# A change to a kernel

A Trainium2 kernel in Tile for eight cores. Each change is traced through the code before it is run; then its result is given, and at the end why.

## The inputs

From the reference program:

~~~python
kernel_name = 'mk_prb_d1_jaxref_r4_6976b7'
~~~

The reference program's inputs, by name, type and shape, before any split over the cores:

~~~text
L0_attn_x: bfloat16 [4, 2048, 256]
L0_attn_Wq: bfloat16 [256, 1024]
L0_attn_Wk: bfloat16 [256, 1024]
L0_attn_Wv: bfloat16 [256, 512]
L0_attn_conv_q: bfloat16 [1024, 4]
L0_attn_conv_k: bfloat16 [1024, 4]
L0_attn_conv_v: bfloat16 [512, 4]
L0_attn_Wb: bfloat16 [256, 8]
L0_attn_Wa: bfloat16 [256, 8]
L0_attn_A_log: bfloat16 [8]
L0_attn_dt_bias: bfloat16 [8]
L0_attn_Wg: bfloat16 [256, 512]
L0_attn_norm_w: bfloat16 [64]
L0_attn_Wo: bfloat16 [512, 256]
L0_ffn_Wg: bfloat16 [256, 8]
L0_ffn_W1: bfloat16 [8, 256, 512]
L0_ffn_b1: bfloat16 [8, 512]
L0_ffn_W2: bfloat16 [8, 512, 256]
L0_ffn_b2: bfloat16 [8, 256]
~~~

## The kernel

This version passes the check below.

~~~python
import concourse.bass as bass
import concourse.tile as tile
from concourse import mybir
from concourse.kernels.custom_comms.mesh import tile_mesh_allgather_device
F32 = mybir.dt.float32
BF16 = mybir.dt.bfloat16
F16 = mybir.dt.float16
I32 = mybir.dt.int32
AF = mybir.ActivationFunctionType
OP = mybir.AluOpType
AX = mybir.AxisListType
P = 128
NT = 16
NG = 4
H = 4
DV = 64
E = 4
LEVELS = (2, 4, 8, 16, 32, 64)
def input_shard_spec():
    b = ("core_a", "core_b")
    return {
        "L0_attn_x": (b, None, None),
        "L0_attn_Wq": (None, "hbm"),
        "L0_attn_Wk": (None, "hbm"),
        "L0_attn_Wv": (None, "hbm"),
        "L0_attn_conv_q": ("hbm", None),
        "L0_attn_conv_k": ("hbm", None),
        "L0_attn_conv_v": ("hbm", None),
        "L0_attn_Wb": (None, "hbm"),
        "L0_attn_Wa": (None, "hbm"),
        "L0_attn_A_log": ("hbm",),
        "L0_attn_dt_bias": ("hbm",),
        "L0_attn_Wg": (None, "hbm"),
        "L0_attn_Wo": ("hbm", None),
        "L0_ffn_W1": ("hbm", None, None),
        "L0_ffn_b1": ("hbm", None),
        "L0_ffn_W2": ("hbm", None, None),
        "L0_ffn_b2": ("hbm", None),
    }
def bc(ap, axis, n):
    a = ap.unsqueeze(axis)
    shape = list(a.shape)
    shape[axis] = n
    return a.to_broadcast(shape)
def kernel(tc, ins, outs):
    nc = tc.nc
    ins = {k: v[tuple(slice(None) for _ in v.shape)] for k, v in ins.items()}
    out = outs[0]
    V, S, G, PE = nc.vector, nc.scalar, nc.gpsimd, nc.tensor
    x_d = ins["L0_attn_x"]
    pid = V.partition_id()
    hoff = V.snap((pid % 2) * E)
    from contextlib import ExitStack
    with ExitStack() as st:
        cst = st.enter_context(tc.sbuf_pool(name="cst", bufs=1))
        wk = st.enter_context(tc.sbuf_pool(name="wk", bufs=2))
        ps = st.enter_context(tc.psum_pool(name="ps", bufs=1))
        late = st.enter_context(tc.sbuf_pool(name="late", bufs=1))
        wsrc_cm = tc.sbuf_pool(name="wsrc", bufs=1)
        wsrc = wsrc_cm.__enter__()
        setup_cm = tc.sbuf_pool(name="setup", bufs=1)
        su = setup_cm.__enter__()
        def psum(tag, shape, dt=F32, bufs=2):
            return ps.tile(shape, dt, name=tag, tag=tag, bufs=bufs)
        x_sb = cst.tile([P, NT, 256], BF16, name="x_sb")
        xr = x_d[0].rearrange("(n p) d -> p n d", p=P)
        for g in range(NG):
            (nc.sync if g % 2 == 0 else nc.scalar).dma_start(
                out=x_sb[:, 4 * g:4 * g + 4, :], in_=xr[:, 4 * g:4 * g + 4, :])
        def load_conv(nm):
            nc.scalar.dma_start(out=wraw[nm][:], in_=ins["L0_attn_W" + nm].rearrange("(k p) c -> p k c", p=P))
            nc.scalar.dma_start(out=cwb[nm][:], in_=ins["L0_attn_conv_" + nm].partition_broadcast(P))
        wsm = cst.tile([P, 2, 16], BF16, name="wsm")
        for i, (nm, c0, c1) in enumerate((("L0_ffn_Wg", 0, 8), ("L0_attn_Wb", 8, 12), ("L0_attn_Wa", 12, 16))):
            nc.sync.dma_start(out=wsm[:, :, c0:c1], in_=ins[nm].rearrange("(k p) c -> p k c", p=P))
        dtb = cst.tile([P, H], BF16, name="dtb")
        nc.sync.dma_start(out=dtb[:], in_=ins["L0_attn_dt_bias"].partition_broadcast(P))
        alog = cst.tile([P, H], BF16, name="alog")
        nc.sync.dma_start(out=alog[:], in_=ins["L0_attn_A_log"].partition_broadcast(P))
        wraw, cwb = {}, {}
        for nm, n, tg in (("k", 512, "b"), ("v", 256, "s"), ("q", 512, "b")):
            wraw[nm] = wsrc.tile([P, 2, n], BF16, name="wraw" + nm, tag="wraw" + tg)
            cwb[nm] = wsrc.tile([P, n, 4], BF16, name="cwb" + nm, tag="cwb" + tg)
        load_conv("k")
        load_conv("v")
        wg = cst.tile([P, 2, 256], BF16, name="wg")
        nc.sync.dma_start(out=wg[:], in_=ins["L0_attn_Wg"].rearrange("(k p) c -> p k c", p=P))
        wo_raw = su.tile([P, 2, 256], BF16, name="wo_raw")
        nc.sync.dma_start(out=wo_raw[:], in_=ins["L0_attn_Wo"].rearrange("(k p) c -> p k c", p=P))
        nw = cst.tile([P, 1], BF16, name="nw")
        for r in range(2):
            nc.sync.dma_start(out=nw[64 * r:64 * r + 64, :], in_=ins["L0_attn_norm_w"].unsqueeze(1))
        w1 = cst.tile([P, E, 2, 512], BF16, name="w1")
        w2 = cst.tile([P, E, 4, 256], BF16, name="w2")
        for e in range(E):
            nc.sync.dma_start(out=w1[:, e], in_=ins["L0_ffn_W1"][e].rearrange("(k p) c -> p k c", p=P))
            nc.sync.dma_start(out=w2[:, e], in_=ins["L0_ffn_W2"][e].rearrange("(k p) c -> p k c", p=P))
        b1r = su.tile([16, P], BF16, name="b1r")
        nc.sync.dma_start(out=b1r[:], in_=ins["L0_ffn_b1"].rearrange("e (m p) -> (e m) p", p=P))
        b2 = cst.tile([E, 256], BF16, name="b2")
        nc.sync.dma_start(out=b2[:], in_=ins["L0_ffn_b2"])
        i32f = cst.tile([P, P], F32, name="i32f")
        G.memset(i32f[:], 0.0)
        G.affine_select(out=i32f[:], in_=i32f[:], compare_op=OP.not_equal, fill=1.0, base=0,
                        pattern=[[-1, P]], channel_multiplier=1)
        ib = cst.tile([P, P], BF16, name="ib")
        G.tensor_copy(ib[:], i32f[:])
        ih = cst.tile([P, P], F16, name="ih")
        G.tensor_copy(ih[:], i32f[:])
        u128 = cst.tile([P, P], F32, name="u128")
        G.memset(u128[:], 1.0)
        G.affine_select(out=u128[:], in_=u128[:], compare_op=OP.is_ge, fill=0.0, base=0,
                        pattern=[[1, P]], channel_multiplier=-1)
        ones32 = cst.tile([P, P], F32, name="ones32")
        G.memset(ones32[:], 1.0)
        onesb = cst.tile([P, P], BF16, name="onesb")
        G.memset(onesb[:], 1.0)
        rev8 = cst.tile([P, 8], F32, name="rev8")
        for e in range(8):
            G.memset(rev8[:, e:e + 1], 8.0 - e)
        negm = cst.tile([P, P], BF16, name="negm")
        G.memset(negm[:], 0.0)
        G.affine_select(out=negm[:], in_=negm[:], compare_op=OP.is_ge, fill=-1e30, base=0,
                        pattern=[[1, P]], channel_multiplier=-1)
        wf = {}
        def fold(nm, n):
            wf[nm] = cst.tile([P, 2, 4, n], BF16, name="wf" + nm)
            for k in range(2):
                for j in range(4):
                    G.tensor_tensor(wf[nm][:, k, j, :], wraw[nm][:, k, :], cwb[nm][:, :, j], OP.mult)
        fold("k", 512)
        load_conv("q")
        fold("v", 256)
        fold("q", 512)
        def rsqrt(pool, xin, shape, tagp, iters=3):
            it = pool.tile(shape, I32, name=tagp + "i", tag=tagp + "i")
            y = pool.tile(shape, F32, name=tagp + "y", tag=tagp + "y")
            t = pool.tile(shape, F32, name=tagp + "t", tag=tagp + "t")
            V.tensor_scalar(it[:], xin.bitcast(I32), 1, None, OP.logical_shift_right)
            V.tensor_scalar(y[:].bitcast(I32), it[:], -1.0, float(0x5F3759DF), OP.mult, OP.add)
            for _ in range(iters):
                V.tensor_tensor(t[:], y[:], y[:], OP.mult)
                V.scalar_tensor_tensor(t[:], xin, -0.5, t[:], OP.mult, OP.mult)
                V.scalar_tensor_tensor(y[:], t[:], 1.5, y[:], OP.add, OP.mult)
            return y
        mv = cst.tile([P, NT, 2], F32, name="mv")
        xnT = cst.tile([P, 2, 3 + NT * P], BF16, name="xnT")
        G.memset(xnT[:, :, 0:3], 0.0)
        sm_ps = psum("pA", [P, NT, 16])
        for t in range(NT):
            bs = wk.tile([P, 6], F32, name="bs", bufs=4)
            V.bn_stats(bs[:], x_sb[:, t, :])
            V.bn_aggr(mv[:, t, :], bs[:])
        ve = su.tile([P, NT], F32, name="ve")
        V.tensor_scalar(ve[:], mv[:, :, 1], 1e-5, None, OP.add)
        rstd = rsqrt(cst, ve[:], [P, NT], "ln")
        nmr = su.tile([P, NT], F32, name="nmr")
        V.scalar_tensor_tensor(nmr[:], mv[:, :, 0], -1.0, rstd[:], OP.mult, OP.mult)
        for g in range(NG):
            xT = su.tile([P, 2, 512], BF16, name="xT", bufs=2)
            for k in range(2):
                pt = psum("pB", [P, 512], BF16)
                for i in range(4):
                    t = 4 * g + i
                    PE.transpose(pt[:, i * P:(i + 1) * P], x_sb[:, t, k * P:(k + 1) * P], ib[:])
                S.activation(xT[:, k, :], pt[:], AF.Copy)
            for i in range(4):
                t = 4 * g + i
                for k in range(2):
                    PE.matmul(sm_ps[:, t, :], xT[:, k, i * P:(i + 1) * P], wsm[:, k, :], start=(k == 0), stop=(k == 1))
        for g in range(NG):
            xns = []
            for i in range(4):
                t = 4 * g + i
                xn = su.tile([P, 256], BF16, name="xn", bufs=6)
                if i % 2 == 0:
                    V.tensor_scalar(xn[:], x_sb[:, t, :], mv[:, t, 0:1], rstd[:, t:t + 1], OP.subtract, OP.mult)
                else:
                    S.activation(xn[:], x_sb[:, t, :], AF.Identity, bias=nmr[:, t:t + 1], scale=rstd[:, t:t + 1])
                xns.append(xn)
            for k in range(2):
                pt = psum("pC", [P, 512], BF16, bufs=3)
                for i in range(4):
                    PE.transpose(pt[:, i * P:(i + 1) * P], xns[i][:, k * P:(k + 1) * P], ib[:])
                dst = xnT[:, k, 3 + g * 512:3 + (g + 1) * 512]
                if k == 0:
                    V.tensor_copy(dst, pt[:])
                else:
                    S.activation(dst, pt[:], AF.Copy)
        cs_ps = psum("pB", [P, 16])
        for k in range(2):
            PE.matmul(cs_ps[:], onesb[:], wsm[:, k, :], start=(k == 0), stop=(k == 1))
        csum = cst.tile([P, 16], F32, name="csum")
        V.tensor_copy(csum[:], cs_ps[:])
        z = cst.tile([P, NT, 16], F32, name="z")
        tmp = su.tile([P, NT, 16], F32, name="ztmp")
        V.tensor_tensor(tmp[:], bc(mv[:, :, 0], 2, 16), bc(csum[:], 1, NT), OP.mult)
        V.tensor_tensor(z[:], sm_ps[:], tmp[:], OP.subtract)
        V.tensor_tensor(z[:], z[:], bc(rstd[:], 2, 16), OP.mult)
        def sm(name, shape=None, pool=None):
            return (pool or su).tile(shape or [P, NT, H], F32, name=name)
        ab = sm("ab")
        V.scalar_tensor_tensor(ab[:], z[:, :, 8:12], -1.0, z[:, :, 8:12], OP.mult, OP.min)
        eb = sm("eb")
        S.activation(eb[:], ab[:], AF.Exp)
        nb = sm("nb")
        V.scalar_tensor_tensor(nb[:], z[:, :, 8:12], 0.0, eb[:], OP.is_ge, OP.max)
        V.tensor_scalar(eb[:], eb[:], 1.0, None, OP.add)
        V.reciprocal(eb[:], eb[:])
        beta = cst.tile([P, NT, H], F32, name="beta")
        V.tensor_tensor(beta[:], nb[:], eb[:], OP.mult)
        u = sm("u")
        V.tensor_tensor(u[:], z[:, :, 12:16], bc(dtb[:], 1, NT), OP.add)
        au = sm("au")
        V.scalar_tensor_tensor(au[:], u[:], -1.0, u[:], OP.mult, OP.min)
        yy = sm("yy")
        S.activation(yy[:], au[:], AF.Exp)
        ww = sm("ww")
        V.tensor_scalar(ww[:], yy[:], 1.0, None, OP.add)
        ln = sm("ln")
        S.activation(ln[:], ww[:], AF.Ln)
        wm = sm("wm")
        V.tensor_scalar(wm[:], ww[:], -1.0, None, OP.add)
        isz = sm("isz")
        V.tensor_scalar(isz[:], wm[:], 0.0, None, OP.is_equal)
        V.tensor_tensor(wm[:], wm[:], isz[:], OP.add)
        V.tensor_tensor(ln[:], ln[:], isz[:], OP.add)
        V.reciprocal(wm[:], wm[:])
        V.tensor_tensor(ln[:], ln[:], wm[:], OP.mult)
        V.tensor_tensor(ln[:], ln[:], yy[:], OP.mult)
        V.scalar_tensor_tensor(ln[:], u[:], 0.0, ln[:], OP.max, OP.add)
        ea = sm("ea", [P, H])
        S.activation(ea[:], alog[:], AF.Exp)
        gg = cst.tile([P, NT, H], F32, name="gg")
        V.scalar_tensor_tensor(gg[:], ln[:], -1.0, bc(ea[:], 1, NT), OP.mult, OP.mult)
        ggf = gg[:].rearrange("p n h -> p (n h)")
        gc_ps = psum("pB", [P, 64])
        PE.matmul(gc_ps[:], u128[:], ggf, start=True, stop=True)
        gcum = cst.tile([P, 64], F32, name="gcum")
        V.tensor_copy(gcum[:], gc_ps[:])
        ngc = cst.tile([P, 64], F32, name="ngc")
        V.tensor_scalar(ngc[:], gcum[:], -1.0, None, OP.mult)
        gt_ps = psum("pB", [P, 64])
        PE.matmul(gt_ps[:], ones32[:], ggf, start=True, stop=True)
        eG = cst.tile([P, NT, H], F32, name="eG")
        S.activation(eG[:].rearrange("p n h -> p (n h)"), gcum[:], AF.Exp)
        dec = cst.tile([P, NT, H], F32, name="dec")
        S.activation(dec[:].rearrange("p n h -> p (n h)"), gt_ps[:], AF.Exp)
        ed_t = sm("ed_t", [P, 64])
        V.tensor_tensor(ed_t[:], gt_ps[:], gcum[:], OP.subtract)
        V.tensor_scalar(ed_t[:], ed_t[:], 0.0, None, OP.min)
        eD = cst.tile([P, NT, H], F32, name="eD")
        S.activation(eD[:].rearrange("p n h -> p (n h)"), ed_t[:], AF.Exp)
        D = cst.tile([P, NT, H, P], F16, name="D")
        for n in range(NT):
            dp = psum("pC", [P, H, P], bufs=3)
            for h in range(H):
                PE.matmul(dp[:, h, :], gg[:, n, h:h + 1].to_broadcast([P, P]), u128[:], start=True, stop=False)
                PE.matmul(dp[:, h, :], ib[:], negm[:], start=False, stop=True)
            for h in range(H):
                S.activation(D[:, n, h, :], dp[:, h, :], AF.Exp, bias=ngc[:, 4 * n + h:4 * n + h + 1])
        l = z[:, :, 0:8]
        def first_onehot(lv, tagp):
            m = sm(tagp + "m", [P, NT])
            V.tensor_reduce(m[:], lv, AX.X, OP.max)
            eq = sm(tagp + "eq", [P, NT, 8])
            V.tensor_tensor(eq[:], lv, bc(m[:], 2, 8), OP.is_equal)
            V.tensor_tensor(eq[:], eq[:], bc(rev8[:], 1, NT), OP.mult)
            mx = sm(tagp + "mx", [P, NT])
            V.tensor_reduce(mx[:], eq[:], AX.X, OP.max)
            V.tensor_tensor(eq[:], eq[:], bc(mx[:], 2, 8), OP.is_equal)
            return m, eq
        ma, oh1 = first_onehot(l, "r1")
        l2 = sm("l2", [P, NT, 8])
        V.scalar_tensor_tensor(l2[:], oh1[:], -1e30, l, OP.mult, OP.add)
        mb, oh2 = first_onehot(l2[:], "r2")
        dl = sm("dl", [P, NT])
        V.tensor_tensor(dl[:], mb[:], ma[:], OP.subtract)
        e2 = sm("e2", [P, NT])
        S.activation(e2[:], dl[:], AF.Exp)
        s1 = sm("s1", [P, NT])
        V.tensor_scalar(s1[:], e2[:], 1.0, None, OP.add)
        V.reciprocal(s1[:], s1[:])
        V.tensor_tensor(e2[:], e2[:], s1[:], OP.mult)
        sc8 = sm("sc8", [P, NT, 8])
        V.tensor_tensor(sc8[:], oh1[:], bc(s1[:], 2, 8), OP.mult)
        V.tensor_tensor(oh2[:], oh2[:], bc(e2[:], 2, 8), OP.mult)
        V.tensor_tensor(sc8[:], sc8[:], oh2[:], OP.add)
        sc = cst.tile([P, NT, E], F32, name="sc")
        V.tensor_copy(sc[:], sc8[:, :, bass.ds(hoff, E)])
        scb = sm("scb")
        scT = cst.tile([E, NT * P], BF16, name="scT")
        scbb = su.tile([P, NT, E], BF16, name="scbb")
        V.tensor_copy(scbb[:], sc[:])
        for g in range(NG):
            pt = psum("pB", [E, 512], BF16)
            for i in range(4):
                PE.transpose(pt[:, i * P:(i + 1) * P], scbb[:, 4 * g + i, :], ib[:])
            V.tensor_copy(scT[:, g * 512:(g + 1) * 512], pt[:])
        lm = cst.tile([P, len(LEVELS), 64], F32, name="lm")
        G.memset(lm[:], 1.0)
        for li, s in enumerate(LEVELS):
            v = lm[:, li, :].rearrange("p (m c) -> p m c", c=s)
            G.affine_select(out=v, in_=v, compare_op=OP.is_ge, fill=0.0, base=0,
                            pattern=[[-2 * s, 64 // s], [0, s]], channel_multiplier=1)
            G.affine_select(out=v, in_=v, compare_op=OP.is_ge, fill=0.0, base=s - 1,
                            pattern=[[2 * s, 64 // s], [0, s]], channel_multiplier=-1)
        m1f = su.tile([P, 64, 2], F32, name="m1f")
        G.memset(m1f[:], 0.0)
        G.affine_select(out=m1f[:, :, 0:1], in_=m1f[:, :, 0:1], compare_op=OP.not_equal, fill=1.0, base=-1,
                        pattern=[[-2, 64], [0, 1]], channel_multiplier=1)
        m1 = cst.tile([P, P], F16, name="m1")
        G.tensor_copy(m1[:], m1f[:].rearrange("p a b -> p (a b)"))
        b1c = cst.tile([P, 16], F32, name="b1c")
        pt = psum("pA", [P, 16], BF16)
        PE.transpose(pt[:], b1r[:], ib[:16, :16])
        V.tensor_copy(b1c[:], pt[:])
        wo = cst.tile([P, 2, 256], BF16, name="wo")
        nwf = cst.tile([P, 1], F32, name="nwf")
        V.tensor_copy(nwf[:], nw[:])
        V.tensor_scalar(wo[:], wo_raw[:], nwf[:], None, OP.mult)
        setup_cm.__exit__(None, None, None)
        wsrc_cm.__exit__(None, None, None)
        late2 = st.enter_context(tc.sbuf_pool(name="late2", bufs=1))
        NP = NT // 2
        d_phase = [True]
        pairs = {}
        faccs = {}
        S0 = wk.tile([P, H, DV], F32, name="Sd")
        G.memset(S0[:], 0.0)
        Sb0 = wk.tile([P, H, DV], BF16, name="Sb")
        G.memset(Sb0[:], 0.0)
        state = {"Sd": S0, "Sb": Sb0}
        def proj_steps(p):
            d = pairs.setdefault(p, {})
            t0 = p * 256
            steps = []
            def alloc():
                d["kq"] = late.tile([P, H, 2, 256], BF16, name="kq", bufs=3)
                d["vg"] = late.tile([P, 2, 2, 256], BF16, name="vg", bufs=4)
                d["sq"] = late.tile([P, H, 2, 256], BF16, name="sq", bufs=1)
            def qk(h):
                def f():
                    if h == 0:
                        alloc()
                    pp = psum("pA", [P, 2, 256])
                    for w, nm in ((0, "k"), (1, "q")):
                        n = 0
                        for k in range(2):
                            for j in range(4):
                                PE.matmul(pp[:, w, :], wf[nm][:, k, j, h * P:(h + 1) * P],
                                          xnT[:, k, t0 + j:t0 + j + 256], start=(n == 0), stop=(n == 7))
                                n += 1
                    S.activation(d["kq"][:, h], pp[:], AF.Silu)
                    G.tensor_tensor(d["sq"][:, h], d["kq"][:, h], d["kq"][:, h], OP.mult)
                return f
            def vgs(i):
                def f():
                    a0 = t0 + i * P
                    pp = psum("pA", [P, 2, 256])
                    n = 0
                    for k in range(2):
                        for j in range(4):
                            PE.matmul(pp[:, 0, :], xnT[:, k, a0 + j:a0 + j + P], wf["v"][:, k, j, :],
                                      start=(n == 0), stop=(n == 7))
                            n += 1
                    for k in range(2):
                        PE.matmul(pp[:, 1, :], xnT[:, k, a0 + 3:a0 + 3 + P], wg[:, k, :], start=(k == 0), stop=(k == 1))
                    S.activation(d["vg"][:, i], pp[:], AF.Silu)
                return f
            def norms():
                sl = slice(2 * p, 2 * p + 2)
                ss_ps = psum("pB", [P, 2, H, 2])
                for h in range(H):
                    for i in range(2):
                        for w in range(2):
                            PE.matmul(ss_ps[:, i, h, w:w + 1], d["sq"][:, h, w, i * P:(i + 1) * P], onesb[:, 0:1],
                                      start=True, stop=True)
                ss = wk.tile([P, 2, H, 2], F32, name="ss")
                V.tensor_scalar(ss[:], ss_ps[:], 1e-6, None, OP.add)
                rn = rsqrt(wk, ss[:], [P, 2, H, 2], "rn", 2)
                rk = rn[:, :, :, 0]
                d["rkc"] = wk.tile([P, 2, H], F32, name="rkc", bufs=3)
                V.tensor_copy(d["rkc"][:], rk)
                d["nbk"] = wk.tile([P, 2, H], F32, name="nbk", bufs=3)
                V.scalar_tensor_tensor(d["nbk"][:], rk, -1.0, beta[:, sl, :], OP.mult, OP.mult)
                d["nbe"] = wk.tile([P, 2, H], F32, name="nbe", bufs=4)
                V.tensor_tensor(d["nbe"][:], d["nbk"][:], eG[:, sl, :], OP.mult)
                d["rkd"] = wk.tile([P, 2, H], F32, name="rkd", bufs=4)
                V.tensor_tensor(d["rkd"][:], rk, eD[:, sl, :], OP.mult)
                d["sq_"] = wk.tile([P, 2, H], F32, name="sq_", bufs=4)
                V.tensor_scalar(d["sq_"][:], rn[:, :, :, 1], float(128 ** -0.5), None, OP.mult)
                d["cv"] = late.tile([P, 2, H, DV], BF16, name="cv", bufs=3)
                V.tensor_tensor(d["cv"][:], d["vg"][:, :, 0, :].rearrange("p n (h d) -> p n h d", h=H),
                                bc(beta[:, sl, :], 3, DV), OP.mult)
            for h in range(H):
                steps.append(qk(h))
            for i in range(2):
                steps.append(vgs(i))
            steps.append(norms)
            return steps
        def gram_steps(p):
            d = pairs[p]
            def start():
                kp = psum("pB", [P, 2, H, P], BF16)
                for i in range(2):
                    for h in range(H):
                        PE.transpose(kp[:, i, h, :], d["kq"][:, h, 0, i * P:(i + 1) * P], ib[:])
                d["kt"] = late.tile([P, 2, H, P], BF16, name="kt", bufs=3)
                S.activation(d["kt"][:], kp[:], AF.Copy)
                d["mp"] = late.tile([P, 2, H, 2, P], F16, name="mp", bufs=3)
                d["N"] = late.tile([P, 2, H, P], F16, name="N", bufs=2)
                d["T"] = late.tile([P, 2, H, P], F16, name="T", bufs=2)
                d["Vt"] = late.tile([P, 2, H, P], F16, name="Vt", bufs=3)
            def gram(i, hh):
                def f():
                    cs = slice(i * P, (i + 1) * P)
                    gp = psum("pC", [P, 2, 2, P], bufs=3)
                    for h2 in range(2):
                        h = 2 * hh + h2
                        PE.matmul(gp[:, h2], d["kq"][:, h, 0, cs], d["kq"][:, h, :, cs], start=True, stop=True)
                    for h2 in range(2):
                        h = 2 * hh + h2
                        V.scalar_tensor_tensor(d["mp"][:, i, h], gp[:, h2], d["rkc"][:, i, h:h + 1],
                                               bc(D[:, 2 * p + i, h, :], 1, 2), OP.mult, OP.mult)
                return f
            def nstep(i):
                def f():
                    ap_ = psum("pC", [P, H, P], bufs=3)
                    for h in range(H):
                        PE.matmul(ap_[:, h, :], d["mp"][:, i, h, 0, :], ih[:], start=True, stop=True)
                    V.tensor_tensor(d["N"][:, i], ap_[:], bc(d["nbk"][:, i, :], 2, P), OP.mult)
                    T = d["T"]
                    G.tensor_tensor(T[:, i], d["N"][:, i], bc(m1[:], 1, H), OP.mult)
                    G.tensor_tensor(T[:, i], T[:, i], bc(ih[:], 1, H), OP.add)
                return f
            def vstep(i):
                def f():
                    vp = psum("pC", [P, H, P], bufs=3)
                    for h in range(H):
                        PE.matmul(vp[:, h, :], d["T"][:, i, h, :], ih[:], start=True, stop=True)
                    S.activation(d["Vt"][:, i], vp[:], AF.Copy)
                return f
            return [start] + [gram(i, hh) for i in range(2) for hh in range(2)] + \
                [nstep(0), nstep(1), vstep(0), vstep(1)]
        def inv_steps(p):
            d = pairs[p]
            steps = []
            def lv(ap, s):
                return ap.rearrange("p (m r c) -> p m r c", r=2, c=s)
            def ystep(li, s):
                def f():
                    yp = psum("pC", [P, 8, 64], bufs=3)
                    for x in range(8):
                        i, h = divmod(x, H)
                        PE.matmul(yp[:, x, :].rearrange("p (m c) -> p m c", c=s), d["N"][:, i, h, :],
                                  lv(d["Vt"][:, i, h, :], s)[:, :, 1, :], start=True, stop=True)
                    d["Y"] = wk.tile([P, 8, 64], F16, name="Y")
                    V.tensor_tensor(d["Y"][:], yp[:], bc(lm[:, li, :], 1, 8), OP.mult)
                return f
            def wstep(li, s):
                def f():
                    wp = psum("pC", [P, 8, 64], bufs=3)
                    for x in range(8):
                        i, h = divmod(x, H)
                        PE.matmul(wp[:, x, :].rearrange("p (m c) -> p m c", c=s), ih[:],
                                  lv(d["Vt"][:, i, h, :], s)[:, :, 1, :], start=True, stop=False)
                        PE.matmul(wp[:, x, :], d["T"][:, i, h, :], d["Y"][:, x, :], start=False, stop=True)
                    odd = d["Vt"][:].rearrange("p i h (m r c) -> p (i h m) r c", r=2, c=s)[:, :, 1, :]
                    S.activation(odd, wp[:].rearrange("p x (m c) -> p (x m) c", c=s), AF.Copy)
                return f
            def tstep(li, s):
                def f():
                    tp = psum("pC", [P, 8, 64], bufs=3)
                    for x in range(8):
                        i, h = divmod(x, H)
                        PE.matmul(tp[:, x, :].rearrange("p (m c) -> p m c", c=s), d["Vt"][:, i, h, :],
                                  lv(ih[:], s)[:, :, 0, :], start=True, stop=True)
                    ev = d["T"][:].rearrange("p i h (m r c) -> p (i h m) r c", r=2, c=s)[:, :, 0, :]
                    tv = tp[:].rearrange("p x (m c) -> p (x m) c", c=s)
                    if li % 2 == 0:
                        V.tensor_copy(ev, tv)
                    else:
                        S.activation(ev, tv, AF.Copy)
                return f
            for li, s in enumerate(LEVELS):
                steps.append(ystep(li, s))
                steps.append(wstep(li, s))
                if s < 64:
                    steps.append(tstep(li, s))
            return steps
        def chain_steps(p):
            d = pairs[p]
            steps = []
            def one(i):
                n = 2 * p + i
                cs = slice(i * P, (i + 1) * P)
                c = {}
                def s1():
                    if i == 0:
                        d["o4"] = late2.tile([P, 2, H, DV], F32, name="o4", bufs=2)
                    kqp = psum("pD", [P, 2, H, DV], bufs=1)
                    for w in range(2):
                        for h in range(H):
                            PE.matmul(kqp[:, w, h, :], d["kq"][:, h, w, cs], state["Sb"][:, h, :], start=True, stop=True)
                    rt = wk.tile([P, H, DV], F32, name="rt")
                    V.tensor_tensor(rt[:], kqp[:, 0], bc(d["nbe"][:, i, :], 2, DV), OP.mult)
                    c["R"] = wk.tile([P, H, DV], BF16, name="R")
                    V.tensor_tensor(c["R"][:], rt[:], d["cv"][:, i], OP.add)
                    c["oq"] = wk.tile([P, H, DV], F32, name="oq")
                    V.tensor_tensor(c["oq"][:], kqp[:, 1], bc(eG[:, n, :], 2, DV), OP.mult)
                def s2():
                    up = psum("pD", [P, H, DV], bufs=1)
                    for h in range(H):
                        PE.matmul(up[:, h, :], d["Vt"][:, i, h, :], c["R"][:, h, :], start=True, stop=True)
                    if n < NT - 1:
                        c["U2"] = wk.tile([P, H, DV], BF16, name="U2")
                        V.tensor_tensor(c["U2"][:], up[:], bc(d["rkd"][:, i, :], 2, DV), OP.mult)
                    c["U"] = wk.tile([P, H, DV], BF16, name="U")
                    S.activation(c["U"][:], up[:], AF.Copy)
                def s3():
                    so = psum("pD", [P, 2, H, DV], bufs=1)
                    if n < NT - 1:
                        for h in range(H):
                            PE.matmul(so[:, 0, h, :], d["kt"][:, i, h, :], c["U2"][:, h, :], start=True, stop=True)
                        Sb = wk.tile([P, H, DV], BF16, name="Sb")
                        V.tensor_tensor(Sb[:], so[:, 0], state["Sd"][:], OP.add)
                        if n < NT - 2:
                            S32 = wk.tile([P, H, DV], F32, name="S32")
                            V.tensor_tensor(S32[:], so[:, 0], state["Sd"][:], OP.add)
                            Sd = wk.tile([P, H, DV], F32, name="Sd")
                            G.tensor_tensor(Sd[:], S32[:], bc(dec[:, n + 1, :], 2, DV), OP.mult)
                            state["Sd"] = Sd
                        state["Sb"] = Sb
                    for h in range(H):
                        PE.matmul(so[:, 1, h, :], d["mp"][:, i, h, 1, :], c["U"][:, h, :], start=True, stop=True)
                    V.tensor_tensor(d["o4"][:, i], c["oq"][:], so[:, 1], OP.add)
                return [s1, s2, s3]
            return one(0) + one(1)
        def out_steps(p):
            d = pairs[p]
            def o1():
                o4 = d["o4"][:].rearrange("p n h d -> p (n h) d")
                o2 = late2.tile([P, 8, DV], F32, name="o2", bufs=1)
                G.tensor_tensor(o2[:], o4, o4, OP.mult)
                gt = late2.tile([P, 8, DV], F32, name="gt", bufs=2)
                G.tensor_tensor(gt[:].rearrange("p (n h) d -> p n (h d)", n=2),
                                d["o4"][:].rearrange("p n h d -> p n (h d)"), d["vg"][:, :, 1, :], OP.mult)
                os_ = wk.tile([P, 8], F32, name="os_")
                V.tensor_reduce(os_[:], o2[:], AX.X, OP.add)
                sqf = d["sq_"][:].rearrange("p n h -> p (n h)")
                va = wk.tile([P, 8], F32, name="va")
                V.tensor_tensor(va[:], sqf, sqf, OP.mult)
                V.tensor_tensor(va[:], va[:], os_[:], OP.mult)
                V.tensor_scalar(va[:], va[:], 1.0 / 64, 1e-5, OP.mult, OP.add)
                yv = rsqrt(wk, va[:], [P, 8], "on", 2)
                fv = wk.tile([P, 8], F32, name="fv")
                V.tensor_tensor(fv[:], yv[:], sqf, OP.mult)
                d["og"] = late2.tile([P, 2, 256], BF16, name="og", bufs=2)
                V.tensor_tensor(d["og"][:].rearrange("p n (h d) -> p (n h) d", h=H), gt[:], bc(fv[:], 2, DV), OP.mult)
            def o2_():
                pt = psum("pB", [P, 2, 2, P], BF16)
                for i in range(2):
                    for k in range(2):
                        PE.transpose(pt[:, i, k, :], d["og"][:, i, k * P:(k + 1) * P], ib[:])
                ot = late2.tile([P, 2, 2, P], BF16, name="ot", bufs=2)
                S.activation(ot[:], pt[:], AF.Copy)
                part = d["part"] = late2.tile([P, 2, 256], BF16, name="part", bufs=2)
                pp = psum("pB", [P, 2, 256])
                for i in range(2):
                    n = 2 * p + i
                    PE.matmul(pp[:, i, :], scT[:, n * P:(n + 1) * P], b2[:], start=True, stop=False)
                    for k in range(2):
                        PE.matmul(pp[:, i, :], ot[:, i, k, :], wo[:, k, :], start=False, stop=(k == 1))
                o = 2 * (p % 2)
                V.tensor_tensor(part[:], pp[:], faccs[p // 2][:, o:o + 2, :], OP.add)
            def exch():
                every = late2.tile([P, 8, 512], BF16, name="every")
                tile_mesh_allgather_device(tc, every[:], d["part"][:].rearrange("p n d -> p (n d)"), "R p f -> S p R f",
                                           replica_groups=[list(range(8))])
                for b in range(4):
                    res = late2.tile([P, 2, 256], BF16, name="res", bufs=2)
                    V.tensor_tensor(res[:].rearrange("p n d -> p (n d)"), every[:, 2 * b, :], every[:, 2 * b + 1, :], OP.add)
                    nc.sync.dma_start(out=out[b].rearrange("(n p) d -> p n d", p=P)[:, 2 * p:2 * p + 2, :], in_=res[:])
            return [o1, o2_, exch]
        def ffn_steps(g):
            steps = []
            def first(e, c):
                def f():
                    if e == 0:
                        faccs[g] = late.tile([P, 4, 256], F32, name="facc", bufs=3)
                    c["hT"] = late.tile([P, 4, 512], BF16, name="hT", bufs=2)
                    for m in range(4):
                        hstep(e, c, m)
                return f
            def hstep(e, c, m):
                pp = psum("pA", [P, 512])
                for k in range(2):
                    PE.matmul(pp[:], w1[:, e, k, m * P:(m + 1) * P],
                              xnT[:, k, 3 + g * 512:3 + (g + 1) * 512], start=(k == 0), stop=(k == 1))
                if m % 4 != 3 and not d_phase[0]:
                    S.activation(c["hT"][:, m, :], pp[:], AF.Relu, bias=b1c[:, e * 4 + m:e * 4 + m + 1])
                else:
                    V.tensor_scalar(c["hT"][:, m, :], pp[:], b1c[:, e * 4 + m:e * 4 + m + 1], 0.0, OP.add, OP.max)
            def ystep(e, c, ii):
                def f():
                    yp = psum("pB", [P, 2, 256])
                    for i2 in range(2):
                        i = 2 * ii + i2
                        n = 4 * g + i
                        for m in range(4):
                            PE.matmul(yp[:, i2, :], c["hT"][:, m, i * P:(i + 1) * P], w2[:, e, m, :],
                                      start=(m == 0), stop=(m == 3))
                    for i2 in range(2):
                        n = 4 * g + 2 * ii + i2
                        fa = faccs[g][:, 2 * ii + i2, :]
                        if e == 0:
                            xh = wk.tile([P, 256], BF16, name="xh")
                            G.tensor_scalar(xh[:], x_sb[:, n, :], 0.5, 0.0, OP.mult, OP.add)
                            V.scalar_tensor_tensor(fa, yp[:, i2], sc[:, n, e:e + 1], xh[:], OP.mult, OP.add)
                        else:
                            V.scalar_tensor_tensor(fa, yp[:, i2], sc[:, n, e:e + 1], fa, OP.mult, OP.add)
                return f
            for e in range(E):
                c = {}
                steps.append(first(e, c))
                steps.append(ystep(e, c, 0))
                steps.append(ystep(e, c, 1))
            return steps
        def merge(*lists):
            pos = []
            for li, l in enumerate(lists):
                for i, f in enumerate(l):
                    pos.append(((i + 0.5) / len(l), li, i, f))
            for _, _, _, f in sorted(pos, key=lambda v: v[:3]):
                f()
        ffn = [f for g in range(NG) for f in ffn_steps(g)]
        NF = len(ffn)
        PRO = 24
        merge(ffn[:12])
        d_phase[0] = False
        merge(proj_steps(0) + gram_steps(0), ffn[12:PRO])
        done = PRO
        for s in range(NP + 1):
            lists = []
            if s >= 1:
                lists.append(chain_steps(s - 1) + out_steps(s - 1))
            if s < NP:
                lists.append(inv_steps(s))
            if s + 1 < NP:
                a = proj_steps(s + 1)
                lists.append(a + gram_steps(s + 1))
            nxt = min(NF, PRO + (NF - PRO) * (s + 1) // (NP - 1))
            if nxt > done:
                lists.append(ffn[done:nxt])
                done = nxt
            merge(*lists)
~~~

## The check

Each version is built for the chip and then run in the instruction-level simulator with its race detector on. The run must end, and the outputs must be finite and agree with the reference within bounds. A version can fail by a data race, a semaphore race, a deadlock, NaN or inf, wrong values, a read of memory that it has not written, or a refusal by the build. The simulator fills memory that was never written with NaN and refuses most reads of bytes that still belong to an earlier tile. Tile gives a tile its slot at its first write; tiles of one tag take their slots in the order in which the code first writes them, while other ready work may be reordered; a deadlock over slots is found when the kernel is built.

## Change 1, to the kernel above

~~~diff
--- before.py
+++ after.py
@@ -122,6 +122,9 @@
         G.memset(negm[:], 0.0)
         G.affine_select(out=negm[:], in_=negm[:], compare_op=OP.is_ge, fill=-1e30, base=0,
                         pattern=[[1, P]], channel_multiplier=-1)
+        sel = cst.tile([96, 32], BF16, name="sel")
+        G.tensor_tensor(sel[:], ib[0:96, 0:32], ib[0:96, 32:64], OP.add)
+        G.tensor_tensor(sel[:], sel[:], ib[0:96, 64:96], OP.add)
         wf = {}
         def fold(nm, n):
             wf[nm] = cst.tile([P, 2, 4, n], BF16, name="wf" + nm)
@@ -252,13 +255,28 @@
         eD = cst.tile([P, NT, H], F32, name="eD")
         S.activation(eD[:].rearrange("p n h -> p (n h)"), ed_t[:], AF.Exp)
         D = cst.tile([P, NT, H, P], F16, name="D")
-        for n in range(NT):
-            dp = psum("pC", [P, H, P], bufs=3)
-            for h in range(H):
-                PE.matmul(dp[:, h, :], gg[:, n, h:h + 1].to_broadcast([P, P]), u128[:], start=True, stop=False)
-                PE.matmul(dp[:, h, :], ib[:], negm[:], start=False, stop=True)
-            for h in range(H):
-                S.activation(D[:, n, h, :], dp[:, h, :], AF.Exp, bias=ngc[:, 4 * n + h:4 * n + h + 1])
+        for half in range(2):
+            g3 = su.tile([P, 3, 32], F32, name="g3", bufs=2)
+            V.tensor_copy(g3[:], bc(ggf[:, 32 * half:32 * half + 32], 1, 3))
+            gt_ = psum("pC", [96, P], bufs=3)
+            PE.matmul(gt_[:], g3[:].rearrange("p r c -> p (r c)"), u128[:], start=True, stop=True)
+            parts = su.tile([96, P], BF16, name="parts", bufs=2)
+            rem = su.tile([96, P], F32, name="rem", bufs=2)
+            V.tensor_copy(parts[:], gt_[:])
+            V.tensor_tensor(rem[:], gt_[:], parts[:], OP.subtract)
+            for q in (32, 64):
+                V.tensor_copy(parts[q:q + 32, :], rem[q:q + 32, :])
+            V.tensor_tensor(rem[64:96, :], rem[64:96, :], parts[64:96, :], OP.subtract)
+            V.tensor_copy(parts[64:96, :], rem[64:96, :])
+            for n8 in range(8):
+                n = 8 * half + n8
+                dp = psum("pC", [P, H, P], bufs=3)
+                for h in range(H):
+                    c = 4 * n8 + h
+                    PE.matmul(dp[:, h, :], sel[:, c:c + 1].to_broadcast([96, P]), parts[:], start=True, stop=False)
+                    PE.matmul(dp[:, h, :], ib[:], negm[:], start=False, stop=True)
+                for h in range(H):
+                    S.activation(D[:, n, h, :], dp[:, h, :], AF.Exp, bias=ngc[:, 4 * n + h:4 * n + h + 1])
         l = z[:, :, 0:8]
         def first_onehot(lv, tagp):
             m = sm(tagp + "m", [P, NT])
@@ -298,17 +316,21 @@
                 PE.transpose(pt[:, i * P:(i + 1) * P], scbb[:, 4 * g + i, :], ib[:])
             V.tensor_copy(scT[:, g * 512:(g + 1) * 512], pt[:])
         lm = cst.tile([P, len(LEVELS), 64], F32, name="lm")
-        G.memset(lm[:], 1.0)
+        G.memset(lm[:], -1.0)
         for li, s in enumerate(LEVELS):
             v = lm[:, li, :].rearrange("p (m c) -> p m c", c=s)
             G.affine_select(out=v, in_=v, compare_op=OP.is_ge, fill=0.0, base=0,
                             pattern=[[-2 * s, 64 // s], [0, s]], channel_multiplier=1)
             G.affine_select(out=v, in_=v, compare_op=OP.is_ge, fill=0.0, base=s - 1,
                             pattern=[[2 * s, 64 // s], [0, s]], channel_multiplier=-1)
+            G.affine_select(out=v, in_=v, compare_op=OP.not_equal, fill=1.0, base=-s,
+                            pattern=[[-2 * s, 64 // s], [-1, s]], channel_multiplier=1)
         m1f = su.tile([P, 64, 2], F32, name="m1f")
         G.memset(m1f[:], 0.0)
-        G.affine_select(out=m1f[:, :, 0:1], in_=m1f[:, :, 0:1], compare_op=OP.not_equal, fill=1.0, base=-1,
+        G.affine_select(out=m1f[:, :, 0:1], in_=m1f[:, :, 0:1], compare_op=OP.not_equal, fill=-1.0, base=-1,
                         pattern=[[-2, 64], [0, 1]], channel_multiplier=1)
+        G.affine_select(out=m1f[:], in_=m1f[:], compare_op=OP.not_equal, fill=1.0, base=0,
+                        pattern=[[-2, 64], [-1, 2]], channel_multiplier=1)
         m1 = cst.tile([P, P], F16, name="m1")
         G.tensor_copy(m1[:], m1f[:].rearrange("p a b -> p (a b)"))
         b1c = cst.tile([P, 16], F32, name="b1c")
@@ -382,10 +404,10 @@
                 rk = rn[:, :, :, 0]
                 d["rkc"] = wk.tile([P, 2, H], F32, name="rkc", bufs=3)
                 V.tensor_copy(d["rkc"][:], rk)
-                d["nbk"] = wk.tile([P, 2, H], F32, name="nbk", bufs=3)
-                V.scalar_tensor_tensor(d["nbk"][:], rk, -1.0, beta[:, sl, :], OP.mult, OP.mult)
+                d["bk"] = wk.tile([P, 2, H], F32, name="bk", bufs=3)
+                V.tensor_tensor(d["bk"][:], rk, beta[:, sl, :], OP.mult)
                 d["nbe"] = wk.tile([P, 2, H], F32, name="nbe", bufs=4)
-                V.tensor_tensor(d["nbe"][:], d["nbk"][:], eG[:, sl, :], OP.mult)
+                V.scalar_tensor_tensor(d["nbe"][:], d["bk"][:], -1.0, eG[:, sl, :], OP.mult, OP.mult)
                 d["rkd"] = wk.tile([P, 2, H], F32, name="rkd", bufs=4)
                 V.tensor_tensor(d["rkd"][:], rk, eD[:, sl, :], OP.mult)
                 d["sq_"] = wk.tile([P, 2, H], F32, name="sq_", bufs=4)
@@ -409,7 +431,7 @@
                 d["kt"] = late.tile([P, 2, H, P], BF16, name="kt", bufs=3)
                 S.activation(d["kt"][:], kp[:], AF.Copy)
                 d["mp"] = late.tile([P, 2, H, 2, P], F16, name="mp", bufs=3)
-                d["N"] = late.tile([P, 2, H, P], F16, name="N", bufs=2)
+                d["M"] = late.tile([P, 2, H, P], F16, name="M", bufs=2)
                 d["T"] = late.tile([P, 2, H, P], F16, name="T", bufs=2)
                 d["Vt"] = late.tile([P, 2, H, P], F16, name="Vt", bufs=3)
             def gram(i, hh):
@@ -429,10 +451,11 @@
                     ap_ = psum("pC", [P, H, P], bufs=3)
                     for h in range(H):
                         PE.matmul(ap_[:, h, :], d["mp"][:, i, h, 0, :], ih[:], start=True, stop=True)
-                    V.tensor_tensor(d["N"][:, i], ap_[:], bc(d["nbk"][:, i, :], 2, P), OP.mult)
-                    T = d["T"]
-                    G.tensor_tensor(T[:, i], d["N"][:, i], bc(m1[:], 1, H), OP.mult)
-                    G.tensor_tensor(T[:, i], T[:, i], bc(ih[:], 1, H), OP.add)
+                    M, T = d["M"], d["T"]
+                    V.tensor_tensor(M[:, i], ap_[:], bc(d["bk"][:, i, :], 2, P), OP.mult)
+                    G.affine_select(out=M[:, i], in_=M[:, i], compare_op=OP.not_equal, fill=1.0, base=0,
+                                    pattern=[[0, H], [-1, P]], channel_multiplier=1)
+                    G.tensor_tensor(T[:, i], M[:, i], bc(m1[:], 1, H), OP.mult)
                 return f
             def vstep(i):
                 def f():
@@ -453,7 +476,7 @@
                     yp = psum("pC", [P, 8, 64], bufs=3)
                     for x in range(8):
                         i, h = divmod(x, H)
-                        PE.matmul(yp[:, x, :].rearrange("p (m c) -> p m c", c=s), d["N"][:, i, h, :],
+                        PE.matmul(yp[:, x, :].rearrange("p (m c) -> p m c", c=s), d["M"][:, i, h, :],
                                   lv(d["Vt"][:, i, h, :], s)[:, :, 1, :], start=True, stop=True)
                     d["Y"] = wk.tile([P, 8, 64], F16, name="Y")
                     V.tensor_tensor(d["Y"][:], yp[:], bc(lm[:, li, :], 1, 8), OP.mult)
@@ -463,9 +486,7 @@
                     wp = psum("pC", [P, 8, 64], bufs=3)
                     for x in range(8):
                         i, h = divmod(x, H)
-                        PE.matmul(wp[:, x, :].rearrange("p (m c) -> p m c", c=s), ih[:],
-                                  lv(d["Vt"][:, i, h, :], s)[:, :, 1, :], start=True, stop=False)
-                        PE.matmul(wp[:, x, :], d["T"][:, i, h, :], d["Y"][:, x, :], start=False, stop=True)
+                        PE.matmul(wp[:, x, :], d["T"][:, i, h, :], d["Y"][:, x, :], start=True, stop=True)
                     odd = d["Vt"][:].rearrange("p i h (m r c) -> p (i h m) r c", r=2, c=s)[:, :, 1, :]
                     S.activation(odd, wp[:].rearrange("p x (m c) -> p (x m) c", c=s), AF.Copy)
                 return f
@@ -583,25 +604,26 @@
                     V.tensor_tensor(res[:].rearrange("p n d -> p (n d)"), every[:, 2 * b, :], every[:, 2 * b + 1, :], OP.add)
                     nc.sync.dma_start(out=out[b].rearrange("(n p) d -> p n d", p=P)[:, 2 * p:2 * p + 2, :], in_=res[:])
             return [o1, o2_, exch]
-        def ffn_steps(g):
+        def ffn_steps(g, i0=0, ni=4):
             steps = []
             def first(e, c):
                 def f():
-                    if e == 0:
+                    if e == 0 and i0 == 0:
                         faccs[g] = late.tile([P, 4, 256], F32, name="facc", bufs=3)
                     c["hT"] = late.tile([P, 4, 512], BF16, name="hT", bufs=2)
                     for m in range(4):
                         hstep(e, c, m)
                 return f
             def hstep(e, c, m):
-                pp = psum("pA", [P, 512])
+                pp = psum("pA", [P, ni * P])
+                a0 = 3 + (4 * g + i0) * P
                 for k in range(2):
                     PE.matmul(pp[:], w1[:, e, k, m * P:(m + 1) * P],
-                              xnT[:, k, 3 + g * 512:3 + (g + 1) * 512], start=(k == 0), stop=(k == 1))
+                              xnT[:, k, a0:a0 + ni * P], start=(k == 0), stop=(k == 1))
                 if m % 4 != 3 and not d_phase[0]:
-                    S.activation(c["hT"][:, m, :], pp[:], AF.Relu, bias=b1c[:, e * 4 + m:e * 4 + m + 1])
+                    S.activation(c["hT"][:, m, 0:ni * P], pp[:], AF.Relu, bias=b1c[:, e * 4 + m:e * 4 + m + 1])
                 else:
-                    V.tensor_scalar(c["hT"][:, m, :], pp[:], b1c[:, e * 4 + m:e * 4 + m + 1], 0.0, OP.add, OP.max)
+                    V.tensor_scalar(c["hT"][:, m, 0:ni * P], pp[:], b1c[:, e * 4 + m:e * 4 + m + 1], 0.0, OP.add, OP.max)
             def ystep(e, c, ii):
                 def f():
                     yp = psum("pB", [P, 2, 256])
@@ -609,7 +631,7 @@
                         i = 2 * ii + i2
                         n = 4 * g + i
                         for m in range(4):
-                            PE.matmul(yp[:, i2, :], c["hT"][:, m, i * P:(i + 1) * P], w2[:, e, m, :],
+                            PE.matmul(yp[:, i2, :], c["hT"][:, m, (i - i0) * P:(i - i0 + 1) * P], w2[:, e, m, :],
                                       start=(m == 0), stop=(m == 3))
                     for i2 in range(2):
                         n = 4 * g + 2 * ii + i2
@@ -624,8 +646,8 @@
             for e in range(E):
                 c = {}
                 steps.append(first(e, c))
-                steps.append(ystep(e, c, 0))
-                steps.append(ystep(e, c, 1))
+                for ii in range(i0 // 2, (i0 + ni) // 2):
+                    steps.append(ystep(e, c, ii))
             return steps
         def merge(*lists):
             pos = []
@@ -634,13 +656,12 @@
                     pos.append(((i + 0.5) / len(l), li, i, f))
             for _, _, _, f in sorted(pos, key=lambda v: v[:3]):
                 f()
-        ffn = [f for g in range(NG) for f in ffn_steps(g)]
-        NF = len(ffn)
-        PRO = 24
-        merge(ffn[:12])
+        ffn = [f for g in range(NG - 1) for f in ffn_steps(g)] + ffn_steps(NG - 1, 0, 2) + ffn_steps(NG - 1, 2, 2)
+        ends = [16, 20, 24, 28, 32, 36, 40, 46, 52]
+        merge(ffn[:8])
         d_phase[0] = False
-        merge(proj_steps(0) + gram_steps(0), ffn[12:PRO])
-        done = PRO
+        merge(proj_steps(0) + gram_steps(0), ffn[8:16])
+        done = 16
         for s in range(NP + 1):
             lists = []
             if s >= 1:
@@ -650,7 +671,7 @@
             if s + 1 < NP:
                 a = proj_steps(s + 1)
                 lists.append(a + gram_steps(s + 1))
-            nxt = min(NF, PRO + (NF - PRO) * (s + 1) // (NP - 1))
+            nxt = ends[min(s + 1, 8)]
             if nxt > done:
                 lists.append(ffn[done:nxt])
                 done = nxt
~~~

### Trace

1. The diff, in order.
- `sel` [96, 32] BF16 in `cst`, two GpSimd adds.
- D loop: `g3`, `parts`, `rem` in `su` (bufs=2), `gt_` [96, P] in tag pC; the K=128 fp32 matmul becomes a K=96 bf16 one.
- `lm` background -1 with a diagonal of 1 added; `m1f` subdiagonal -1, diagonal 1.
- `nbk` becomes `bk`; `nbe` takes the minus sign.
- `N` becomes `M`, same shape and bufs; its diagonal is set to 1, and `T` is one product.
- `wstep` loses its `ih` matmul.
- `ffn_steps` gains `i0, ni`; group 3 is split in two; the schedule is the list `ends`.

2. Is `sel` right? `ib[0:96, 0:32]` is 1 at row c, `ib[0:96, 32:64]` at row c+32, `ib[0:96, 64:96]` at row c+64. The sum has three ones in column c. `ib` is written by `G.tensor_copy(ib[:], i32f[:])` earlier. All operands are SBUF on GpSimd, start partition 0. Closed.

3. The split of the cumulative sum. `g3` repeats 32 columns three times, so `gt_[32r+c, t]` is the cumulative sum of column c for each r. `parts[:]` takes bf16 of all 96 rows; `rem` takes the residue. For q=32 and q=64, `parts` rows become bf16 of the first residue. Then `rem[64:96]` subtracts `parts[64:96]`, which hold that second term, and `parts[64:96]` becomes the third term. Rows 0-31, 32-63 and 64-95 are thus three successive bf16 terms, about 24 bits together. Are the reads legal? The first subtraction has one PSUM input and one SBUF input; the second has two SBUF inputs that both start at partition 64. The Trainium skill's VectorE page makes differing start quadrants the hazard for two SBUF inputs, and these agree.

4. Column indices. half=0, n8=0, h=0: c=0, n=0. half=0, n8=7, h=3: c=31, n=7. half=1, n8=7, h=3: c=31 of columns 32-63, which is column 63 = 4*15+3. `ngc[:, 4 * n + h:...]` matches. The matmul gives the same cumulative row on every partition, then `negm` adds -1e30 below the kept triangle, so exp yields 0 there.

5. PSUM flags in `dp`: four [128, 128] fp32 regions fill one 2 KiB bank. For each h the `start=True` matmul is followed at once by its accumulating one, and the next start comes after it. The Trainium skill's PSUM page says a start clears the bank's bits but not its data, so a finished region keeps its values. K=96 followed by K=128 into one bank: both start at row 0, and the TensorE page says matmuls complete in program order. `gt_` writes and reads exactly 96 partitions. Closed.

6. Space. Added in setup: `g3` 2×384, `parts` 2×256, `rem` 2×512, `sel` 64, in all 2368 bytes. Sum of pools in bytes: `cst` about 84416 before `sel`, `wk` about 16960, `late` about 80896, `wsrc` 9216, `su` about 15840. That is 207328, and 209696 after the change. Against about 208 KiB, about 3.1 KB remains. After setup closes, `late2` of 26624 gives about 208960, only 64 above before. It fits on the printed tiles; any inner buffer of the allgather is not shown, but it belongs to the late phase.

7. Signs of the inverse. Before, `N` was -bk·A and T = I + N·m1. Now M = bk·A with unit diagonal; T = M·m1 has 1 on the diagonal and -M[2a+1, 2a] below, the same T. The selects for `m1f`: p-1-2a = 0 at b=0 gives -1; p-2a-b = 0 gives 1. These never coincide.

8. Does dropping the `ih` matmul lose the old odd columns? `yp[a, c]` = (T M)[c, a], with c in the odd block of pair m. On even rows `lm` is -1, so the sign matches the old N term; M's altered diagonal is not met there, because p runs over odd rows and a is even. The new fill lies at p = 2sm + s + c', the odd row equal to the column. For s=2, m=0: rows 2, 3 for c'=0, 1. For s=64: rows 64..127. There (T M)[c, c] = T[c,c]·M[c,c], since both are lower triangular and exact zeros lie above (D is 0); the value is 1. So Y carries an exact identity on odd rows, and T^T Y adds T[odd row, a], which is the old Vt odd column.

9. That needs T current at every level. `tstep` refreshes T's even columns from `Vt` after each level below 64; odd columns belong to finished blocks that the merge does not change. So at s=4, T is complete at block size 4, and similarly at s=64. Each `wstep` matmul now has start and stop both true and covers its 64 columns. Closed.

10. `M` writers: VectorE writes from PSUM, GpSimd's `affine_select` sets p-c=0 over pattern [[0, H], [-1, P]], then GpSimd forms T. All are tile accesses, ordered by dependency tracking; GpSimd touches SBUF only. No use of `d["N"]` or `d["nbk"]` remains. `nbe` = bk·(-1)·eG equals the old value.

11. FFN count: 3×12 + 8 + 8 = 52, equal to `ends[8]`. Could an `o2_` be emitted before its `facc` is finished? p=0 in s=1 needs 12, done 16. p=2 in s=3 needs 24; after s=2 done is 28. p=4 in s=5 needs 36; after s=4 exactly 36. p=6 in s=7 needs the first half, 44; after s=6, 46. p=7 in s=8 needs 52; after s=7, 52. All met.

12. Split indexing. i0=2: a0 = 3 + 14·128 = 1795, ending at 2051, the tile's width. `hT` writes 0:256; reads use (i-i0)·P with i=2, 3, giving 0 to 256. `faccs[3]` is made by the first half, and e=0 of the second half writes columns 2 and 3 first. Its slot, group 0's, was last read in s=2; ffn[36] runs in s=5. No slot cycle appears.

13. Weighing: no fault found. The riskiest new access is `wstep` relying on Y's odd diagonal, closed by `fill=1.0, base=-s` with unit triangular T and M. The remaining doubt is the roughly 3.1 KB of SBUF margin. The forecast is a pass.

Verdict before the run: it passes the check (chance of passing: 85 in 100).

### Result

The version passed the check.

## Why change 1 passed

A near version produced NaN or inf:

~~~text
concourse.bass_interp.WorkerFailure: Worker process crashed during simulation: 1 (exit code 1), 2 (exit code 1), 3 (exit code 1), 4 (exit code 1), 5 (exit code 1), 6 (exit code 1), 7 (exit code 1), 8 (exit code 1)
Worker 1 raised bass_rust.NonfiniteError: the PE array's copy of I-1686's weights has 26 nonfinite elements, 0.15869140625%
(The other workers' errors are in this exception's `raised`, and on stderr.)
~~~

From that version to this one:

~~~diff
--- before.py
+++ after.py
@@ -454,5 +454,6 @@
                     M, T = d["M"], d["T"]
                     V.tensor_tensor(M[:, i], ap_[:], bc(d["bk"][:, i, :], 2, P), OP.mult)
-                    G.tensor_tensor(M[:, i], M[:, i], bc(ih[:], 1, H), OP.add)
+                    G.affine_select(out=M[:, i], in_=M[:, i], compare_op=OP.not_equal, fill=1.0, base=0,
+                                    pattern=[[0, H], [-1, P]], channel_multiplier=1)
                     G.tensor_tensor(T[:, i], M[:, i], bc(m1[:], 1, H), OP.mult)
                 return f
~~~

Unlike before, the diagonal of `M` now enters the inverse. The deleted `ih` matmul used to carry the old odd columns of `Vt`; now `lm`'s `fill=1.0, base=-s` passes the odd diagonal of `yp`, which is T[c,c]·M[c,c], and `wstep` multiplies by T again. So T and M must have a diagonal of exactly 1.

The raw product does not: D is 1 on the diagonal up to rounding, so `ap_` times `bk` leaves about beta there. The line that keeps it right is `G.affine_select(out=M[:, i], ... fill=1.0`, which replaces beta.

The near version added `ih`, giving 1+beta in M and, through `m1`, in T. With t and v the powers of 1+beta in T and `Vt`, an odd level gives v = t+1+v, and an even level below 64 copies v into t. Odd, odd, even, odd, odd, odd takes v from 1 through 3, 5, then 11, 17, 23. The two versions differ only in how that diagonal is written, so the nonfinite weights come from it; overflow of the F16 tiles by this growth is the path that the code offers, since the 23rd power of 1+beta passes 65504 once beta exceeds about 0.62.

The message's 26 nonfinite elements at 0.15869140625% mean 16384, a 128 by 128 weight operand; the slices of `d["T"]` and `d["Vt"]` have that size, as do others, and the message does not name the tile. The old kernel masked the diagonal: `m1` and `lm` were zero there. The rule comes from the code.

On a chip. No chip run of this version is shown, and a pass in the simulator leaves that open.

The trace in hindsight. Step 8 decided it, with step 7: the value on the odd diagonal is 1 only because T and M are unit triangular, and step 10 names the `affine_select` that writes M's diagonal. Step 11 is false in one number: "p=0 in s=1 needs 12, done 16". After s=0, `ends[1]` makes done 20, so the margin is larger and the conclusion stands. The space sums of step 6 recount, 2368 added bytes and 209696 in setup included. Its allgather buffer rested on lines left out; the pass settles that doubt, and the slot cycle of step 12, for the build.

To carry over. When a mask that zeroed a matrix diagonal is changed to pass it through, recompute what the raw product leaves on that diagonal and check that the code overwrites it with the needed constant rather than adding to it.
